# A change to a kernel

A Trainium2 kernel in raw Bass. Each change is traced through the code before it is run; then its result is given, and at the end why.

## The inputs

From the reference program:

~~~python
kernel_name = 'mk_seq_preln_d1_jaxref_r4_0fe826'
_drawn_inputs = setup_inputs
def setup_inputs(seed: int=0):
    np.random.seed(seed)
    _w = jnp.asarray
    def _L0_attn_setup():
        import jax, jax.numpy as jnp
        import numpy as np
        N_HEADS = 16
        key = jax.random.key(seed)
        ks = jax.random.split(key, 6)
        B, C, E = (2, 512, 256)
        s = 1.0 / np.sqrt(E)
        return {'x': jax.random.normal(ks[0], (B, C, E), jnp.float32), 'Wq': jax.random.normal(ks[1], (E, E), jnp.float32) * s, 'Wk': jax.random.normal(ks[2], (E, E), jnp.float32) * s, 'Wv': jax.random.normal(ks[3], (E, E), jnp.float32) * s, 'Wo': jax.random.normal(ks[4], (E, E), jnp.float32) * s, 'bo': jnp.zeros((E,), jnp.float32)}
    _L0_attn_in = _L0_attn_setup()
    def _L0_ffn_setup():
        import jax, jax.numpy as jnp
        import numpy as np
        BLOCK_SIZE = 32
        FP6_E2M3_MAX = 7.5
        def _build_fp6_e2m3_grid():
            vals = set()
            for bits in range(64):
                s = bits >> 5 & 1
                e = bits >> 3 & 3
                m = bits & 7
                v = m / 8.0 if e == 0 else (1.0 + m / 8.0) * 2.0 ** (e - 1)
                vals.add(-v if s else v)
            return np.array(sorted(vals), dtype=np.float32)
        _GRID = jnp.asarray(_build_fp6_e2m3_grid())
        def _nearest_on_grid(x, grid):
            idx = jnp.clip(jnp.searchsorted(grid, x), 0, grid.shape[0] - 1)
            idx_lo = jnp.maximum(idx - 1, 0)
            v_hi = grid[idx]
            v_lo = grid[idx_lo]
            return jnp.where(jnp.abs(x - v_lo) <= jnp.abs(x - v_hi), v_lo, v_hi)
        def _mx_quantize(t, eps=1e-30):
            rows, K = t.shape
            blocks = t.reshape(rows, K // BLOCK_SIZE, BLOCK_SIZE)
            scales = jnp.maximum(jnp.max(jnp.abs(blocks), axis=-1) / FP6_E2M3_MAX, eps)
            q = _nearest_on_grid(blocks / scales[..., None], _GRID)
            return (q, scales)
        key = jax.random.key(seed)
        k1, k2, k3 = jax.random.split(key, 3)
        x = jax.random.normal(k1, (8, 2048, 256), dtype=jnp.float32)
        weight = jax.random.normal(k2, (256, 256), dtype=jnp.float32) * 0.02
        bias = jax.random.normal(k3, (256,), dtype=jnp.float32) * 0.02
        return {'x': x, 'weight': weight, 'bias': bias}
    _L0_ffn_in = _L0_ffn_setup()
    _d = {'L0_attn_x': _L0_attn_in['x'], 'L0_attn_Wq': _L0_attn_in['Wq'], 'L0_attn_Wk': _L0_attn_in['Wk'], 'L0_attn_Wv': _L0_attn_in['Wv'], 'L0_attn_Wo': _L0_attn_in['Wo'], 'L0_attn_bo': _L0_attn_in['bo'], 'L0_ffn_weight': _L0_ffn_in['weight'], 'L0_ffn_bias': _L0_ffn_in['bias']}
    _x0 = _d['L0_attn_x']
    _d['L0_attn_x'] = jax.random.normal(jax.random.fold_in(jax.random.key(seed), 1), (4, 2048, 256), dtype=_x0.dtype)
    del _x0
    return _d
def setup_inputs(seed=0):
    import zlib
    import numpy as np
    out = dict(_drawn_inputs(seed))
    spreads = {'L0_attn_bo': (0.0, 0.1)}
    factors = {'L0_ffn_bias': 2.938}
    for name, (base, spread) in spreads.items():
        noise = np.random.default_rng([zlib.crc32(name.encode()), seed]).standard_normal(out[name].shape)
        drawn = base * np.exp(spread * noise) if base else spread * noise
        out[name] = jnp.asarray(drawn.astype(out[name].dtype))
    for name, factor in factors.items():
        out[name] = (out[name] * factor).astype(out[name].dtype)
    return out
~~~

## The kernel

This version passes the check below. Parts that the changes do not touch are left out, as marked.

~~~python
import concourse.bass as bass
from concourse import mybir
from contextlib import ExitStack
F32 = mybir.dt.float32
BF16 = mybir.dt.bfloat16
I32 = mybir.dt.int32
ALU = mybir.AluOpType
ACT = mybir.ActivationFunctionType
AX = mybir.AxisListType
P = 128
B, C, E = 4, 2048, 256
H, D = 16, 16
HG = 4
NG = B * H // HG
CHUNK = 512
NCH = B * C // CHUNK
TILES = CHUNK // P
QC = C // CHUNK
KB = C // P
EH = E // P
LEVELS = 3
ROWS = 6 * D
# ... lines 23 to 32 left out
STEPS = [(qc, kb) for qc in reversed(range(QC)) for kb in range(TILES * (qc + 1))]
NS = len(STEPS)
ENDS = [s for s, (qc, kb) in enumerate(STEPS) if kb == TILES * (qc + 1) - 1]
# ... lines 36 to 49 stand in the diff
    ctx_scratch = nc.dram_tensor("ctx_scratch", [B, QC, H // HG, P, TILES * HG * D], F32, kind="Internal").ap()
    x_dram = x.rearrange("b (n j p) e -> (b n) p j e", p=P, j=TILES)
    out_dram = out.rearrange("b (n j p) e -> (b n) p j e", p=P, j=TILES)
    with ExitStack() as stack:
        def sbuf(name, shape, dt=F32):
            return stack.enter_context(nc.sbuf_tensor(name, [P] + shape, dt))
        def sem(name):
            return stack.enter_context(nc.semaphore(name))
        ident = sbuf("ident", [P])
        identb = sbuf("identb", [P], BF16)
        maskb = sbuf("maskb", [P], BF16)
        zerob = sbuf("zerob", [CHUNK], BF16)
        eps = sbuf("eps", [1])
# ... lines 63 to 73 left out
        moments = sbuf("moments", [TILES, 2])
        deviation = sbuf("deviation", [TILES])
# ... lines 76 to 84 left out
        xn = [view(TILES * E).rearrange("p (j e) -> p j e", j=TILES) for u in range(2)]
        xnT = [view(EH * CHUNK).rearrange("p (e n) -> p e n", e=EH) for u in range(2)]
        rest = [view(CHUNK) for m in range(4)]
        parts = [[view(LEVELS * CHUNK // 2).bitcast(BF16).rearrange("p (l n) -> p l n", l=LEVELS)
                  for m in range(4)] for u in range(2)]
        v_out = [view(H // HG * TILES * HG * VW).rearrange("p (g j h d) -> p g j h d", g=H // HG, j=TILES, h=HG)
                 for u in range(2)]
        k_rows = [sbuf(f"k_rows{u}", [HG, C], BF16) for u in range(2)]
        q_rows = [sbuf(f"q_rows{u}", [HG, C], BF16) for u in range(2)]
# ... lines 94 to 106 left out
        xdT = view(EH * CHUNK).rearrange("p (e n) -> p e n", e=EH)
# ... lines 108 to 113 left out
        xd = [view(TILES * E).rearrange("p (j e) -> p j e", j=TILES) for u in range(2)]
# ... lines 115 to 119 left out
        bank = [stack.enter_context(nc.psum_tensor(f"bank{i}", [P, CHUNK], F32)) for i in range(4)]
        score_bank = [stack.enter_context(nc.psum_tensor(f"scores{i}", [P, 2, CHUNK], F32)) for i in range(2)]
        max_bank = bank[0:2]
# ... lines 123 to 132 left out
        xn_ready = sem("xn_ready")
        xn_turned = sem("xn_turned")
        xnT_ready = sem("xnT_ready")
        proj_ready = sem("proj_ready")
        high_ready = sem("high_ready")
        rest_ready = sem("rest_ready")
        mid_ready = sem("mid_ready")
        low_ready = sem("low_ready")
        qk_stored = [sem(f"qk_stored{u}") for u in range(2)]
        v_ready = sem("v_ready")
        v_copied = sem("v_copied")
        v_stored = [sem(f"v_stored{u}") for u in range(2)]
        kq_loaded = [[sem(f"kq_loaded{u}_{c}") for c in range(QC)] for u in range(2)]
# ... lines 146 to 148 left out
        piece_ready = sem("piece_ready")
        piece_used = sem("piece_used")
# ... lines 151 to 153 left out
        scores_ready = sem("scores_ready")
        probs_ready = sem("probs_ready")
        probs_masked = sem("probs_masked")
        values_done = sem("values_done")
        acc_copied = sem("acc_copied")
        acc_turned = sem("acc_turned")
        ctx_ready = sem("ctx_ready")
        den_inverted = sem("den_inverted")
        ctx_stored = [sem(f"ctx_stored{u}") for u in range(2)]
# ... lines 163 to 168 left out
        var2_ready = sem("var2_ready")
        dev2_ready = sem("dev2_ready")
# ... lines 171 to 174 left out
        xd_ready = sem("xd_ready")
        xd_turned = sem("xd_turned")
        xdT_ready = sem("xdT_ready")
        ffn_ready = sem("ffn_ready")
        y_ready = sem("y_ready")
        y_stored = [sem(f"y_stored{u}") for u in range(2)]
        wf_ready = sem("wf_ready")
        wf_turned = sem("wf_turned")
# ... lines 183 to 200 stand in the diff
            with eng.Fori(0, NG // 2 - 1) as i:
                body(i * 2, i, 0, False, False)
                body(i * 2 + 1, i, 1, False, False)
            i = NG // 2 - 1
            body(2 * i, i, 0, True, False)
# ... lines 206 to 211 stand in the diff
            sp.dma_start(bias_o[0:1, :], bo.rearrange("(a n) -> a n", a=1)).then_inc(weights_loaded, 16)
            sp.dma_start(bias_f[0:1, :], bf.rearrange("(a n) -> a n", a=1)).then_inc(weights_loaded, 16)
            def load_store(new, old):
                if new:
                    n, half, u = new
                    if not first_use(new):
                        wait_alone(sp, xn_ready, n - 1)
                    sp.dma_start(x_in[u][:, :, :], x_dram[bass.ds(n, 1), :, :, :].rearrange("a p j e -> (a p) j e")
                                 ).then_inc(x_loaded[u], 16)
                if old:
                    n, half, u = old
                    for m in range(4):
                        wait_alone(sp, low_ready, n * 4 + m + 1)
                        sp.dma_start(
                            qk_scratch[m // 2, :, (m % 2) * P:(m % 2 + 1) * P, bass.ds(n * CHUNK, CHUNK)]
                            .rearrange("l p n -> p l n"), parts[u][m]).then_inc(qk_stored[u], 16)
                    wait_alone(sp, v_copied, n * 2 + 2)
                    sp.dma_start(
                        v_scratch.rearrange("b c g p n -> (b c) p g n")[bass.ds(n, 1), :, :, :]
                        .rearrange("a p g n -> (a p) g n"),
# ... lines 232 to 239 stand in the diff
                batch_tokens = (g // QC) * C + c * CHUNK
                head_row = (g % QC) * HG * D
                for which, rows, stack_ in ((0, q_rows, Q_STACK), (1, k_rows, K_STACK)):
# ... lines 243 to 262 left out
            wait_alone(sp, rows_ready, 1)
            load_max_rows(0)
            def feed(g, half, u, last_pair, last):
                def refill(j):
                    if not last_pair:
# ... lines 268 to 274 stand in the diff
                        ctx_out[j % 2][:, :, :, :].rearrange("p j h d -> p (j h d)")).then_inc(ctx_stored[j % 2], 16)
# ... lines 276 to 278 left out
                store_ctx(1)
# ... lines 280 to 297 stand in the diff
                        wait_alone(sp, mid_x_ready, n - 1)
                        wait_alone(sp, ctx_turned, n - 1)
                    sp.dma_start(x_in[u][:, :, :], x_dram[bass.ds(n, 1), :, :, :].rearrange("a p j e -> (a p) j e")
                                 ).then_inc(x_again[u], 16)
                    for g in range(H // HG):
                        src = ctx_scratch.rearrange("b c g p n -> (b c) g p n")[bass.ds(n, 1), g, :, :]
                        sp.dma_start(ctx_in[u][:, :, g * HG * D:(g + 1) * HG * D],
# ... lines 305 to 316 stand in the diff
            nc.gpsimd.memset(maskb[:, :], 0.0)
            nc.gpsimd.memset(identb[:, :], 0.0).then_inc(const_step, 1)
# ... lines 319 to 332 left out
            def mask(g, half, u, last_pair, last):
                for d, s in enumerate(DIAGONAL):
                    qc, kb = STEPS[s]
                    j = kb - TILES * qc
                    wait_alone(pool, probs_ready, (g * NS + s) * 2 + 2)
                    tri = probs[s % 2][:, :, j * P:(j + 1) * P]
                    nc.gpsimd.affine_select(out=tri, in_=tri, compare_op=ALU.is_ge, fill=0.0, base=0,
# ... lines 340 to 350 stand in the diff
                    pool.wait_ge(odd_chain, n + 1)
# ... lines 352 to 409 stand in the diff
                                             ACT.Exp, scale=SCALE).then_inc(probs_ready, 1)
# ... lines 411 to 417 stand in the diff
                    act.wait_ge(attn_ready, n)
                    nc.scalar.copy(ctxT, score_bank[0][:, :, :]).then_inc(ctxT_ready, 1)
# ... lines 420 to 433 stand in the diff
            nc.vector.memset(max_parts[:, :, :, :], LOWEST)
# ... lines 435 to 442 left out
            def chained(base, per, order):
                count = [0]
                def link_(instruction):
                    count[0] += 1
# ... lines 447 to 453 stand in the diff
                link(nc.vector.tensor_scalar(scale, amax, 1.0 / FP6_MAX, MIN_SCALE, ALU.mult, ALU.max))
# ... lines 455 to 477 left out
            nc.vector.tensor_copy(w_fT[:, :, :], score_bank[1][:, :, 0:E]).then_inc(wfT_ready, 1)
            for u in range(2):
                nc.vector.memset(v_out[u][:, :, :, :, D:VW], 1.0)
            nc.vector.memset(ones_row[0:1, :], 1.0).then_inc(ones_ready, 1)
# ... lines 482 to 490 stand in the diff
                    link_(ins)
                    dve.sem_inc(waits_passed, 1)
# ... lines 493 to 498 stand in the diff
                        dve.wait_ge(xn_turned, n - 1)
                    for j in range(TILES):
                        ins = nc.vector.tensor_scalar(xn[u][:, j, :], x_in[u][:, j, :], moments[:, j, 0:1],
# ... lines 502 to 514 stand in the diff
            base_b = links_a
# ... lines 516 to 527 stand in the diff
                dve.wait_ge(rows_turned, group)
                link_(nc.vector.tensor_scalar(neg_max[:, 0, :], maxima[:, :], -1.0, None, ALU.mult))
# ... lines 530 to 534 left out
            def copy_rows(group, loaded):
# ... lines 536 to 539 left out
                nc.vector.tensor_copy(max_rows[0:HG * KB, 1, :],
                                      turn_bank[0:HG * KB, :].bitcast(BF16)[:, P:2 * P]).then_inc(rows_ready, 1)
            for n4 in range(NP * HG):
                take_piece(0, n4)
            split_maxima(0)
# ... lines 545 to 578 stand in the diff
                        "p a (j e) -> p (a j) e", e=E), in1=x_in[u][:, :, :], op=ALU.add))
                    for j in range(TILES):
                        ins = nc.vector.bn_stats(stats[:, j, :], x_mid[u][:, j, :])
                    ins.then_inc(mid_x_ready, 1)
                    wait_alone(dve, mid_x_ready, n + 1)
                    for j in range(TILES):
                        ins = nc.vector.bn_aggr(moments[:, j, :], stats[:, j, :])
                    ins.then_inc(var2_ready, 1)
                    dve.wait_ge(dev2_ready, n + 1)
                    link_(nc.vector.reciprocal(inv_dev[:, :], deviation[:, :]))
                    dve.wait_ge(xd_ready, n)
                    for j in range(TILES):
                        ins = nc.vector.tensor_scalar(xn2[:, j, :], x_mid[u][:, j, :], moments[:, j, 0:1],
                                                      inv_dev[:, j:j + 1], ALU.subtract, ALU.mult)
# ... lines 593 to 607 stand in the diff
                    nc.vector.tensor_tensor(out=even_sum, in0=flat, in1=lo_round, op=ALU.add).then_inc(round_ready, 1)
                    dve.wait_ge(round_ready, n + 1)
                    link_(nc.vector.tensor_tensor(out=even_sum, in0=even_sum, in1=lo_round, op=ALU.subtract))
# ... lines 611 to 617 stand in the diff
            pe.wait_ge(weights_loaded, 16 * NW)
            pe.wait_ge(wf_ready, 1)
            for o in range(EH):
                for e in range(EH):
                    ins = nc.tensor.transpose(score_bank[1][:, e, o * P:(o + 1) * P], w_f[:, o, e * P:(e + 1) * P],
                                              ident[:, :])
# ... lines 624 to 638 stand in the diff
                    for m in range(4):
                        if not (isinstance(n, int) and n == 0 and m < 2):
                            pe.wait_ge(rest_ready, n * 4 + m - 1)
                        w = (w_q, w_k)[m // 2]
                        for e in range(EH):
# ... lines 644 to 649 stand in the diff
                        for j in range(2):
                            for e in range(EH):
                                t = 2 * j2 + j
                                ins = nc.tensor.matmul(bank[2 + j2][:, j * E:(j + 1) * E],
                                                       xnT[u][:, e, t * P:(t + 1) * P], w_v[:, e, :],
                                                       start=(e == 0), stop=(e == EH - 1))
                        ins.then_inc(v_ready, 1)
            chunk_steps(pe, stage_a)
            pe.wait_ge(xnT_ready, NCH)
            pe.wait_ge(rest_ready, 4 * NCH)
# ... lines 660 to 699 stand in the diff
                if s in DIAGONAL:
                    pe.wait_ge(probs_masked, g * len(DIAGONAL) + DIAGONAL.index(s) + 1)
# ... lines 702 to 754 stand in the diff
                for a in range(2):
                    nc.tensor.matmul(banks[a], ones_row[0:1, :], bias[0:1, None, :].broadcast_to([1, 2, E]),
                                     start=True, stop=False)
                    for j in range(2):
                        for e in range(EH):
                            t = 2 * a + j
# ... lines 761 to 793 stand in the diff
# ... lines 794 to 799 left out
    for name in _INS:
        a = np.ascontiguousarray(inputs[name])
        arrays[f"in_{name}"] = a
        args.append(nc.dram_tensor(f"in_{name}", a.shape, mb.dt.from_np(a.dtype), kind="ExternalInput").ap())
# ... lines 804 to 807 left out
~~~

## The check

Each version is built for the chip and then run in the instruction-level simulator with its race detector on. The run must end, and the outputs must be finite and agree with the reference within bounds. A version can fail by a data race, a semaphore race, a deadlock, NaN or inf, wrong values, a read of memory that it has not written, or a refusal by the build. The simulator fills memory that was never written with NaN and refuses most reads of bytes that still belong to an earlier tile.

## Change 1, to the kernel above

~~~diff
--- before.py
+++ after.py
@@ -36,14 +36,34 @@
 DIAGONAL = [s for s, (qc, kb) in enumerate(STEPS) if kb >= TILES * qc]
 PIECES = [(t, c) for t in range(KB) for c in range(t // TILES + 1)]
 NP = len(PIECES)
-MAX_FIRST, MAX_LAST = 2, 33
 TURN_LAG = 2
 KQ_DMAS = 12
+MAX_FIRST, MAX_LAST = 2, 34
 MAX_ROWS_STEP = 36
-def pieces_at(s):
-    span = MAX_LAST - MAX_FIRST + 1
-    at = lambda n: min(max(n - MAX_FIRST, 0), span) * NP // span
-    return range(at(s), at(s + 1))
+def step_width(s):
+    qc, kb = STEPS[s]
+    return CHUNK - max(kb - TILES * qc, 0) * P
+def piece_width(n4):
+    t, c = PIECES[n4 // HG]
+    return CHUNK if c < t // TILES else (t % TILES + 1) * P
+def first_of_chunk(n4):
+    t, c = PIECES[n4 // HG]
+    return n4 % HG == 0 and t % TILES == 0 and c == 0
+def spread_pieces():
+    room = [step_width(s) if MAX_FIRST <= s <= MAX_LAST else 0 for s in range(NS)]
+    cost = [piece_width(n4) + 64 for n4 in range(NP * HG)]
+    at, done, n4 = [], 0, 0
+    for s in range(NS):
+        limit = sum(room[:s + 1]) / sum(room) * sum(cost)
+        mine = []
+        while n4 < NP * HG and done + cost[n4] / 2 <= limit and room[s]:
+            mine.append(n4)
+            done += cost[n4]
+            n4 += 1
+        at.append(mine)
+    assert n4 == NP * HG
+    return at
+PIECES_AT = spread_pieces()
 def layer_kernel(nc, x, wq, wk, wv, wo, bo, wf, bf, out):
     qk_scratch = nc.dram_tensor("qk_scratch", [2, LEVELS, E, B * C], BF16, kind="Internal").ap()
     v_scratch = nc.dram_tensor("v_scratch", [B, QC, H // HG, P, TILES * HG * VW], F32, kind="Internal").ap()
@@ -183,18 +203,33 @@
         wfT_ready = sem("wfT_ready")
         block = stack.enter_context(nc.Block())
         NW = 7
+        started = [(values_done, 1), (acc_copied, 1), (acc_turned, 1), (ctx_ready, 1), (y_ready, 1), (ffn_ready, 1),
+                   (xdT_ready, 1)]
+        for u in range(2):
+            started += [(qk_stored[u], 16), (v_stored[u], 16), (ctx_stored[u], 16), (y_stored[u], 16)]
+        unit = {semaphore.name: n for semaphore, n in started}
+        def done(eng, semaphore, value):
+            eng.wait_ge(semaphore, value + unit[semaphore.name])
         def wait_alone(eng, semaphore, value):
             eng.wait_ge(semaphore, value)
             eng.sem_inc(waits_passed, 1)
+        def done_alone(eng, semaphore, value):
+            wait_alone(eng, semaphore, value + unit[semaphore.name])
         def chunk_steps(eng, step):
-            def ch(n, half, u):
-                return (n, half, u)
-            step(ch(0, 0, 0), None)
-            step(ch(1, 0, 1), ch(0, 0, 0))
+            step((0, 0, 0), None)
+            step((1, 0, 1), (0, 0, 0))
             with eng.Fori(0, NCH // 2 - 1) as i:
-                step(ch(i * 2 + 2, i + 1, 0), ch(i * 2 + 1, i, 1))
-                step(ch(i * 2 + 3, i + 1, 1), ch(i * 2 + 2, i + 1, 0))
-            step(None, ch(NCH - 1, NCH // 2 - 1, 1))
+                step((i * 2 + 2, i + 1, 0), (i * 2 + 1, i, 1))
+                step((i * 2 + 3, i + 1, 1), (i * 2 + 2, i + 1, 0))
+            step(None, (NCH - 1, NCH // 2 - 1, 1))
+        def chunk_steps3(eng, step):
+            step((0, 0, 0), None, None)
+            step((1, 0, 1), (0, 0, 0), None)
+            with eng.Fori(0, NCH // 2 - 1) as i:
+                step((i * 2 + 2, i + 1, 0), (i * 2 + 1, i, 1), (i * 2, i, 0))
+                step((i * 2 + 3, i + 1, 1), (i * 2 + 2, i + 1, 0), (i * 2 + 1, i, 1))
+            step(None, (NCH - 1, NCH // 2 - 1, 1), (NCH - 2, NCH // 2 - 1, 0))
+            step(None, None, (NCH - 1, NCH // 2 - 1, 1))
         def first_use(chunk):
             return isinstance(chunk[1], int) and chunk[1] == 0
         def groups(eng, body):
@@ -206,6 +241,8 @@
             body(2 * i + 1, i, 1, True, True)
         @block.sync
         def _(sp):
+            for semaphore, n in started:
+                sp.sem_inc(semaphore, n)
             for w_sb, w in ((w_q, wq), (w_k, wk), (w_v, wv), (w_o, wo)):
                 sp.dma_start(w_sb[:, :, :], w.rearrange("(e p) n -> p e n", p=P)).then_inc(weights_loaded, 16)
             sp.dma_start(w_f[:, :, :], wf.rearrange("(e p) n -> p e n", p=P)).then_inc(weights_loaded, 16)
@@ -232,8 +269,8 @@
                         v_out[u].rearrange("p g j h d -> p g (j h d)")).then_inc(v_stored[u], 16)
             chunk_steps(sp, load_store)
             for u in range(2):
-                wait_alone(sp, qk_stored[u], 64 * NCH // 2)
-                wait_alone(sp, v_stored[u], 16 * NCH // 2)
+                done_alone(sp, qk_stored[u], 64 * NCH // 2)
+                done_alone(sp, v_stored[u], 16 * NCH // 2)
             K_STACK = ((0, 3, 0, 1), (3, 2, 0, 1), (5, 1, 0, 1))
             Q_STACK = ((0, 3, 0, 0), (3, 2, 1, 0), (5, 1, 2, 0))
             def load_rows(g, half, u, c):
@@ -268,7 +305,7 @@
                         wait_alone(sp, scores_ready, (g * NS + ENDS[j] + 1) * 2)
                         load_rows(g + 2, half + 1, u, QC - 1 - j)
                 def store_ctx(j):
-                    wait_alone(sp, ctx_ready, g * QC + j + 1)
+                    done_alone(sp, ctx_ready, g * QC + j + 1)
                     sp.dma_start(
                         ctx_scratch[bass.ds(g // QC, 1), QC - 1 - j, bass.ds(g % QC, 1), :, :]
                         .rearrange("a g p n -> (a g p) n"),
@@ -280,18 +317,18 @@
                 refill(2)
                 if not last:
                     wait_alone(sp, rows_ready, g + 2)
-                    wait_alone(sp, scores_ready, g * NS * 2)
+                    wait_alone(sp, scores_ready, g * NS * 2 + 1)
                     load_max_rows(1 - u)
                 store_ctx(2)
                 refill(3)
                 if not last_pair:
-                    wait_alone(sp, values_done, g * NS + NS + 1)
+                    done_alone(sp, values_done, g * NS + NS + 1)
                     load_values(g + 2, u)
                 store_ctx(3)
             groups(sp, feed)
             for u in range(2):
-                wait_alone(sp, ctx_stored[u], 16 * NG * QC // 2)
-            def load_store_c(new, old):
+                done_alone(sp, ctx_stored[u], 16 * NG * QC // 2)
+            def load_store_c(new, middle, old):
                 if new:
                     n, half, u = new
                     if not first_use(new):
@@ -305,12 +342,12 @@
                                      src.rearrange("a p (j n) -> (a p) j n", j=TILES)).then_inc(ctx_loaded[u], 16)
                 if old:
                     n, half, u = old
-                    wait_alone(sp, y_ready, n + 1)
+                    done_alone(sp, y_ready, n + 1)
                     sp.dma_start(out_dram[bass.ds(n, 1), :, :, :].rearrange("a p j e -> (a p) j e"), y_out[u]
                                  ).then_inc(y_stored[u], 16)
-            chunk_steps(sp, load_store_c)
+            chunk_steps3(sp, load_store_c)
             for u in range(2):
-                wait_alone(sp, y_stored[u], 16 * NCH // 2)
+                done_alone(sp, y_stored[u], 16 * NCH // 2)
         @block.gpsimd
         def _(pool):
             nc.gpsimd.memset(ident[:, :], 0.0)
@@ -340,11 +377,11 @@
                                             pattern=[[0, HG], [1, P]], channel_multiplier=-1
                                             ).then_inc(probs_masked, 1)
             groups(pool, mask)
-            pool.wait_ge(values_done, NG * NS + 1)
+            done(pool, values_done, NG * NS + 1)
             pool.wait_ge(weights_loaded, 16 * NW)
-            def elementwise(new, old):
-                if new:
-                    n, half, u = new
+            def elementwise(new, middle, old):
+                if middle:
+                    n, half, u = middle
                     pool.wait_ge(round_ready, n + 1)
                     nc.gpsimd.tensor_tensor(out=odd_sum, in0=xn2.rearrange("p j e -> p (j e)"), in1=hi_round,
                                             op=ALU.add).then_inc(odd_chain, 1)
@@ -352,58 +389,66 @@
                     nc.gpsimd.tensor_tensor(out=odd_sum, in0=odd_sum, in1=hi_round, op=ALU.subtract
                                             ).then_inc(odd_ready, 1)
                     pool.wait_ge(grid_ready, n + 1)
-                    if not first_use(new):
+                    if not first_use(middle):
                         pool.wait_ge(xd_turned, n - 1)
                     nc.gpsimd.tensor_tensor(
                         out=xd[u].rearrange("p j (a b) -> p (j a) b", b=BLOCK),
                         in0=even_sum.rearrange("p (a b) -> p a b", b=BLOCK),
                         in1=block_scale[:, :, None].broadcast_to([P, NB, BLOCK]), op=ALU.mult
                     ).then_inc(xd_ready, 1)
-            chunk_steps(pool, elementwise)
+            chunk_steps3(pool, elementwise)
         @block.scalar
         def _(act):
             act.wait_ge(ones_ready, 1)
             def stage_a(new, old):
-                if new:
+                def deviations():
                     n, half, u = new
                     act.wait_ge(var_ready, n + 1)
                     nc.scalar.activation(deviation[:, :], moments[:, :, 1], ACT.Sqrt, bias=eps[:, 0:1]
                                          ).then_inc(dev_ready, 1)
-                if old:
-                    n, half, u = old
-                    def high(m):
-                        act.wait_ge(proj_ready, n * 4 + m + 1)
-                        act.wait_ge(qk_stored[u], half * 64)
-                        nc.scalar.copy(parts[u][m][:, 0, :], bank[m % 2][:, :]).then_inc(high_ready, 1)
-                    def middle(m):
-                        act.wait_ge(rest_ready, n * 4 + m + 1)
-                        nc.scalar.copy(parts[u][m][:, 1, :], rest[m]).then_inc(mid_ready, 1)
+                def high(m):
+                    n, half, u = old
+                    act.wait_ge(proj_ready, n * 4 + m + 1)
+                    done(act, qk_stored[u], half * 64)
+                    nc.scalar.copy(parts[u][m][:, 0, :], bank[m % 2][:, :]).then_inc(high_ready, 1)
+                def middle(m):
+                    n, half, u = old
+                    act.wait_ge(rest_ready, n * 4 + m + 1)
+                    nc.scalar.copy(parts[u][m][:, 1, :], rest[m]).then_inc(mid_ready, 1)
+                if old:
                     high(0)
+                if new:
+                    deviations()
+                if old:
                     high(1)
-                    for m in range(4):
-                        middle(m)
-                        if m + 2 < 4:
-                            high(m + 2)
+                    middle(0)
+                    high(2)
+                    middle(1)
+                    high(3)
+                    middle(2)
+                    middle(3)
+                if new:
+                    n, half, u = new
+                    act.wait_ge(xn_turned, n + 1)
+                    nc.scalar.copy(xnT[u], score_bank[0][:, :, :]).then_inc(xnT_ready, 1)
+                if old:
+                    n, half, u = old
                     for j in range(2):
                         act.wait_ge(v_ready, n * 2 + j + 1)
-                        act.wait_ge(v_stored[u], half * 16)
+                        done(act, v_stored[u], half * 16)
                         nc.scalar.copy(
                             v_out[u][:, :, 2 * j:2 * j + 2, :, 0:D],
                             bank[2 + j][:, :].rearrange("p (j g h d) -> p g j h d", j=2, g=H // HG, h=HG)
                         ).then_inc(v_copied, 1)
-                if new:
-                    n, half, u = new
-                    act.wait_ge(xn_turned, n + 1)
-                    nc.scalar.copy(xnT[u], score_bank[0][:, :, :]).then_inc(xnT_ready, 1)
             chunk_steps(act, stage_a)
             def copy_acc(cc, steps):
-                act.wait_ge(values_done, steps + 1)
-                act.wait_ge(acc_turned, cc)
+                done(act, values_done, steps + 1)
+                done(act, acc_turned, cc)
                 nc.scalar.copy(acc_sb[:, :], acc_bank[:, :]).then_inc(acc_copied, 1)
             def stage_b(g, half, u, last_pair, last):
                 for s, (qc, kb) in enumerate(STEPS):
                     a = max(kb - TILES * qc, 0) * P
-                    act.wait_ge(values_done, g * NS + s)
+                    done(act, values_done, g * NS + s)
                     for i in range(2):
                         act.wait_ge(scores_ready, (g * NS + s) * 2 + i + 1)
                         nc.scalar.activation(probs[s % 2][:, 2 * i:2 * i + 2, a:CHUNK], score_bank[i][:, :, a:CHUNK],
@@ -411,7 +456,12 @@
                     if s in ENDS:
                         copy_acc(g * QC + ENDS.index(s), g * NS + s + 1)
             groups(act, stage_b)
-            def stage_c(new, old):
+            def stage_c(new, middle, old):
+                if middle:
+                    n, half, u = middle
+                    act.wait_ge(var2_ready, n + 1)
+                    nc.scalar.activation(deviation[:, :], moments[:, :, 1], ACT.Sqrt, bias=eps[:, 0:1]
+                                         ).then_inc(dev2_ready, 1)
                 if new:
                     n, half, u = new
                     act.wait_ge(ctx_turned, n + 1)
@@ -420,14 +470,11 @@
                 if old:
                     n, half, u = old
                     act.wait_ge(xd_turned, n + 1)
-                    act.wait_ge(ffn_ready, n)
-                    nc.scalar.copy(xdT, score_bank[0][:, :, :]).then_inc(xdT_ready, 1)
-                if new:
-                    n, half, u = new
-                    act.wait_ge(var2_ready, n + 1)
-                    nc.scalar.activation(deviation[:, :], moments[:, :, 1], ACT.Sqrt, bias=eps[:, 0:1]
-                                         ).then_inc(dev2_ready, 1)
-            chunk_steps(act, stage_c)
+                    done(act, ffn_ready, n)
+                    for e in range(EH):
+                        ins = nc.scalar.copy(xdT[:, e, :], bank[2 + e][:, :])
+                    ins.then_inc(xdT_ready, 1)
+            chunk_steps3(act, stage_c)
         @block.vector
         def _(dve):
             nc.vector.memset(eps[:, :], EPS)
@@ -447,7 +494,7 @@
                     assert count[0] <= per
                     instruction.then_inc(vchain, 1)
                     dve.wait_ge(vchain, base + order * per + count[0])
-                return link_, count
+                return link_
             def quantise(t, lo, hi, even, odd, amax, scale, inv, blocks, link):
                 t3 = t.rearrange("p (a b) -> p a b", b=BLOCK)
                 link(nc.vector.tensor_reduce(amax, t3, AX.X, ALU.max, apply_absolute_value=True))
@@ -482,9 +529,16 @@
             PER_A = 2
             base_a = links[0]
             def stage_a(new, old):
+                def left(m):
+                    n, half, u = old
+                    dve.wait_ge(high_ready, n * 4 + m + 1)
+                    if not (isinstance(n, int) and n == 0):
+                        dve.wait_ge(low_ready, n * 4 + m - 3)
+                    nc.vector.tensor_tensor(out=rest[m], in0=bank[m % 2][:, :], in1=parts[u][m][:, 0, :],
+                                            op=ALU.subtract).then_inc(rest_ready, 1)
                 if new:
                     n, half, u = new
-                    link_, count = chained(base_a, PER_A, n)
+                    link_ = chained(base_a, PER_A, n)
                     dve.wait_ge(x_loaded[u], half * 16 + 16)
                     for j in range(TILES):
                         ins = nc.vector.bn_stats(stats[:, j, :], x_in[u][:, j, :])
@@ -493,6 +547,9 @@
                     for j in range(TILES):
                         ins = nc.vector.bn_aggr(moments[:, j, :], stats[:, j, :])
                     ins.then_inc(var_ready, 1)
+                if old:
+                    left(0)
+                if new:
                     dve.wait_ge(dev_ready, n + 1)
                     link_(nc.vector.reciprocal(inv_dev[:, :], deviation[:, :]))
                     if not first_use(new):
@@ -502,13 +559,8 @@
                                                       inv_dev[:, j:j + 1], ALU.subtract, ALU.mult)
                     ins.then_inc(xn_ready, 1)
                 if old:
-                    n, half, u = old
-                    for m in range(4):
-                        dve.wait_ge(high_ready, n * 4 + m + 1)
-                        if not (isinstance(n, int) and n == 0):
-                            dve.wait_ge(low_ready, n * 4 + m - 3)
-                        nc.vector.tensor_tensor(out=rest[m], in0=bank[m % 2][:, :], in1=parts[u][m][:, 0, :],
-                                                op=ALU.subtract).then_inc(rest_ready, 1)
+                    for m in range(1, 4):
+                        left(m)
             chunk_steps(dve, stage_a)
             links_a = base_a + PER_A * NCH
             PER_B = 4
@@ -516,12 +568,12 @@
             def take_piece(group, n4):
                 t, c = PIECES[n4 // HG]
                 h = n4 % HG
-                width = CHUNK if c < t // TILES else (t % TILES + 1) * P
+                width = piece_width(n4)
                 dve.wait_ge(piece_ready, group * (NP * HG) + n4 + 1)
                 return nc.vector.tensor_reduce(max_parts[:, h, t, c:c + 1], max_bank[n4 % 2][:, 0:width], AX.X,
                                                ALU.max).then_inc(piece_used, 1)
             def split_maxima(group):
-                link_, count = chained(base_b, PER_B, group)
+                link_ = chained(base_b, PER_B, group)
                 dve.wait_ge(piece_used, group * (NP * HG) + NP * HG)
                 link_(nc.vector.tensor_reduce(maxima[:, :], max_parts[:, :, :, :].rearrange("p h t c -> p (h t) c"),
                                               AX.X, ALU.max))
@@ -545,34 +597,33 @@
             copy_rows(0, None)
             def normalise(g, j):
                 turned = turn_bank[:, :].rearrange("p (j h d) -> p j h d", j=TILES, h=HG)
-                dve.wait_ge(acc_turned, g * QC + j + 1)
+                done(dve, acc_turned, g * QC + j + 1)
                 nc.vector.reciprocal(inv_den[:, :, :], turned[:, :, :, D]).then_inc(den_inverted, 1)
                 dve.wait_ge(den_inverted, g * QC + j + 1)
-                dve.wait_ge(ctx_stored[j % 2], (g * (QC // 2) + j // 2) * 16)
+                done(dve, ctx_stored[j % 2], (g * (QC // 2) + j // 2) * 16)
                 nc.vector.tensor_tensor(out=ctx_out[j % 2][:, :, :, :], in0=turned[:, :, :, 0:D],
                                         in1=inv_den[:, :, :, None].broadcast_to([P, TILES, HG, D]),
                                         op=ALU.mult).then_inc(ctx_ready, 1)
             def stage_b(g, half, u, last_pair, last):
                 for s in range(NS):
-                    for j, end in enumerate(ENDS[:-1]):
-                        if s == end + TURN_LAG:
-                            normalise(g, j)
                     if not last:
-                        for piece in pieces_at(s):
-                            for h in range(HG):
-                                take_piece(g + 1, piece * HG + h)
+                        for n4 in PIECES_AT[s]:
+                            take_piece(g + 1, n4)
                         if s == MAX_LAST:
                             split_maxima(g + 1)
                         if s == MAX_ROWS_STEP:
                             copy_rows(g + 1, (row_loaded[u], half * 48 + 48))
+                    for j, end in enumerate(ENDS[:-1]):
+                        if s == end + TURN_LAG:
+                            normalise(g, j)
                 normalise(g, QC - 1)
             groups(dve, stage_b)
             PER_C = 11
             base_c = base_b + PER_B * NG
-            def stage_c(new, old):
-                if new:
-                    n, half, u = new
-                    link_, count = chained(base_c, PER_C, n)
+            def stage_c(new, middle, old):
+                if middle:
+                    n, half, u = middle
+                    link_ = chained(base_c, PER_C, n)
                     dve.wait_ge(x_again[u], half * 16 + 16)
                     dve.wait_ge(attn_ready, n + 1)
                     link_(nc.vector.tensor_tensor(out=x_mid[u], in0=score_bank[1][:, :, :].rearrange(
@@ -593,15 +644,15 @@
                     link_(ins)
                 if old:
                     n, half, u = old
-                    dve.wait_ge(ffn_ready, n + 1)
-                    dve.wait_ge(y_stored[u], half * 16)
+                    done(dve, ffn_ready, n + 1)
+                    done(dve, y_stored[u], half * 16)
                     for a in range(2):
                         ins = nc.vector.tensor_tensor(out=y_out[u][:, 2 * a:2 * a + 2, :],
                                                       in0=bank[a][:, :].rearrange("p (j e) -> p j e", e=E),
                                                       in1=x_mid[u][:, 2 * a:2 * a + 2, :], op=ALU.add)
                     ins.then_inc(y_ready, 1)
-                if new:
-                    n, half, u = new
+                if middle:
+                    n, half, u = middle
                     flat = xn2.rearrange("p j e -> p (j e)")
                     quantise(flat, lo_round, hi_round, even_sum, odd_sum, block_max[:, :], block_scale[:, :],
                              inv_scale[:, :], NB, link_)
@@ -611,7 +662,7 @@
                     dve.wait_ge(odd_ready, n + 1)
                     nc.vector.tensor_tensor(out=even_sum, in0=even_sum, in1=odd_sum, op=ALU.min
                                             ).then_inc(grid_ready, 1)
-            chunk_steps(dve, stage_c)
+            chunk_steps3(dve, stage_c)
         @block.tensor
         def _(pe):
             pe.wait_ge(consts_ready, 1)
@@ -624,15 +675,6 @@
             ins.then_inc(wf_turned, 1)
             pe.wait_ge(ones_ready, 1)
             def stage_a(new, old):
-                if new:
-                    n, half, u = new
-                    pe.wait_ge(xn_ready, n + 1)
-                    pe.wait_ge(xnT_ready, n)
-                    for e in range(EH):
-                        for j in range(TILES):
-                            ins = nc.tensor.transpose(score_bank[0][:, e, j * P:(j + 1) * P],
-                                                      xn[u][:, j, e * P:(e + 1) * P], ident[:, :])
-                    ins.then_inc(xn_turned, 1)
                 if old:
                     n, half, u = old
                     pe.wait_ge(xnT_ready, n + 1)
@@ -644,6 +686,16 @@
                             ins = nc.tensor.matmul(bank[m % 2][:, :], w[:, e, (m % 2) * P:(m % 2 + 1) * P],
                                                    xnT[u][:, e, :], start=(e == 0), stop=(e == EH - 1))
                         ins.then_inc(proj_ready, 1)
+                if new:
+                    n, half, u = new
+                    pe.wait_ge(xn_ready, n + 1)
+                    for e in range(EH):
+                        for j in range(TILES):
+                            ins = nc.tensor.transpose(score_bank[0][:, e, j * P:(j + 1) * P],
+                                                      xn[u][:, j, e * P:(e + 1) * P], ident[:, :])
+                    ins.then_inc(xn_turned, 1)
+                if old:
+                    n, half, u = old
                     for j2 in range(2):
                         if not (isinstance(n, int) and n == 0):
                             pe.wait_ge(v_copied, n * 2 + j2 - 1)
@@ -660,40 +712,38 @@
             pe.wait_ge(v_copied, 2 * NCH)
             nc.tensor.matmul(acc_bank[:, :], zerob[:, 0:P], zerob[:, :], start=True, stop=True
                              ).then_inc(values_done, 1)
-            def max_piece(group, u, piece, wait_bank):
-                t, c = PIECES[piece]
+            def max_piece(group, u, n4, wait_bank=True):
+                t, c = PIECES[n4 // HG]
+                h = n4 % HG
                 diagonal = c == t // TILES
-                width = (t % TILES + 1) * P if diagonal else CHUNK
-                for h in range(HG):
-                    n4 = piece * HG + h
-                    if wait_bank or n4 >= 2:
-                        pe.wait_ge(piece_used, group * (NP * HG) + n4 - 1)
-                    dst = max_bank[n4 % 2]
-                    ins = nc.tensor.matmul(dst[:, 0:width], q_rows[u][0:ROWS, h, t * P:(t + 1) * P],
-                                           k_rows[u][0:ROWS, h, c * CHUNK:c * CHUNK + width],
-                                           start=True, stop=not diagonal)
-                    if diagonal:
-                        ins = nc.tensor.matmul(dst[:, width - P:width], identb[:, :], maskb[:, :],
-                                               start=False, stop=True)
-                    ins.then_inc(piece_ready, 1)
+                width = piece_width(n4)
+                if wait_bank or n4 >= 2:
+                    pe.wait_ge(piece_used, group * (NP * HG) + n4 - 1)
+                dst = max_bank[n4 % 2]
+                ins = nc.tensor.matmul(dst[:, 0:width], q_rows[u][0:ROWS, h, t * P:(t + 1) * P],
+                                       k_rows[u][0:ROWS, h, c * CHUNK:c * CHUNK + width],
+                                       start=True, stop=not diagonal)
+                if diagonal:
+                    ins = nc.tensor.matmul(dst[:, width - P:width], identb[:, :], maskb[:, :],
+                                           start=False, stop=True)
+                ins.then_inc(piece_ready, 1)
             def turn_maxima(group):
                 pe.wait_ge(neg_ready, group + 1)
                 flat = neg_max[:, :, :].rearrange("p l n -> p (l n)")
                 nc.tensor.transpose(turn_bank[:, :].bitcast(BF16)[:, 0:P], flat[:, 0:P], identb[:, :])
                 nc.tensor.transpose(turn_bank[0:HG * KB, :].bitcast(BF16)[:, P:2 * P], flat[:, P:P + HG * KB],
                                     identb[:, :]).then_inc(rows_turned, 1)
-            def scores(g, u, s, wait_probs=True):
+            def head_scores(g, u, s, h, wait_probs=True):
                 qc, kb = STEPS[s]
-                a = max(kb - TILES * qc, 0) * P
-                for h in range(HG):
-                    if h % 2 == 0 and wait_probs:
-                        pe.wait_ge(probs_ready, (g * NS + s) * 2 - 1 + h // 2)
-                    ins = nc.tensor.matmul(score_bank[h // 2][:, h % 2, a:CHUNK],
-                                           k_rows[u][0:ROWS + LEVELS, h, kb * P:(kb + 1) * P],
-                                           q_rows[u][0:ROWS + LEVELS, h, qc * CHUNK + a:(qc + 1) * CHUNK],
-                                           start=True, stop=True)
-                    if h % 2 == 1:
-                        ins.then_inc(scores_ready, 1)
+                a = CHUNK - step_width(s)
+                if h % 2 == 0 and wait_probs:
+                    pe.wait_ge(probs_ready, (g * NS + s) * 2 - 1 + h // 2)
+                ins = nc.tensor.matmul(score_bank[h // 2][:, h % 2, a:CHUNK],
+                                       k_rows[u][0:ROWS + LEVELS, h, kb * P:(kb + 1) * P],
+                                       q_rows[u][0:ROWS + LEVELS, h, qc * CHUNK + a:(qc + 1) * CHUNK],
+                                       start=True, stop=True)
+                if h % 2 == 1:
+                    ins.then_inc(scores_ready, 1)
             def values(g, u, s):
                 qc, kb = STEPS[s]
                 a = max(kb - TILES * qc, 0) * P
@@ -702,53 +752,56 @@
                 else:
                     pe.wait_ge(probs_ready, (g * NS + s) * 2 + 2)
                 if kb == 0:
-                    pe.wait_ge(acc_copied, g * QC + (QC - 1 - qc))
+                    done(pe, acc_copied, g * QC + (QC - 1 - qc))
                 for h in range(HG):
                     ins = nc.tensor.matmul(acc_bank[32 * h:32 * h + VW, a:CHUNK],
                                            v_in[u][:, kb, h * VW:(h + 1) * VW], probs[s % 2][:, h, a:CHUNK],
                                            start=(kb == 0), stop=(s in ENDS))
                 ins.then_inc(values_done, 1)
             def turn_acc(cc):
-                pe.wait_ge(acc_copied, cc + 1)
-                pe.wait_ge(ctx_ready, cc)
+                done(pe, acc_copied, cc + 1)
+                done(pe, ctx_ready, cc)
                 for j in range(TILES):
                     ins = nc.tensor.transpose(turn_bank[:, j * P:(j + 1) * P], acc_sb[:, j * P:(j + 1) * P],
                                               ident[:, :])
                 ins.then_inc(acc_turned, 1)
-            for piece, (t, c) in enumerate(PIECES):
-                if t % TILES == 0 and c == 0:
-                    pe.wait_ge(kq_loaded[0][t // TILES], KQ_DMAS * 16)
-                max_piece(0, 0, piece, False)
+            for n4 in range(NP * HG):
+                if first_of_chunk(n4):
+                    pe.wait_ge(kq_loaded[0][PIECES[n4 // HG][0] // TILES], KQ_DMAS * 16)
+                max_piece(0, 0, n4, wait_bank=False)
             turn_maxima(0)
             pe.wait_ge(row_loaded[0], 48)
-            scores(0, 0, 0, wait_probs=False)
+            for h in range(HG):
+                head_scores(0, 0, 0, h, wait_probs=False)
             def stage_b(g, half, u, last_pair, last):
                 pe.wait_ge(v_loaded[u], half * 16 + 16)
                 for s in range(NS):
-                    if s + 1 < NS:
-                        scores(g, u, s + 1)
-                    elif not last:
+                    if s + 1 == NS and not last:
                         pe.wait_ge(row_loaded[1 - u], (half + u) * 48 + 48)
-                        scores(g + 1, 1 - u, 0)
+                    pieces = [] if last else PIECES_AT[s]
+                    for h in range(HG):
+                        if s + 1 < NS:
+                            head_scores(g, u, s + 1, h)
+                        elif not last:
+                            head_scores(g + 1, 1 - u, 0, h)
+                        for n4 in pieces[h * len(pieces) // HG:(h + 1) * len(pieces) // HG]:
+                            if first_of_chunk(n4):
+                                pe.wait_ge(kq_loaded[1 - u][PIECES[n4 // HG][0] // TILES],
+                                           (half + u) * (KQ_DMAS * 16) + KQ_DMAS * 16)
+                            max_piece(g + 1, 1 - u, n4)
                     for j, end in enumerate(ENDS[:-1]):
                         if s == end + TURN_LAG:
                             pe.wait_ge(rows_ready, g + 2 if s > MAX_ROWS_STEP and not last else g + 1)
                             turn_acc(g * QC + j)
-                    if not last:
-                        for piece in pieces_at(s):
-                            t, c = PIECES[piece]
-                            if t % TILES == 0 and c == 0:
-                                pe.wait_ge(kq_loaded[1 - u][t // TILES], (half + u) * (KQ_DMAS * 16) + KQ_DMAS * 16)
-                            max_piece(g + 1, 1 - u, piece, True)
-                        if s == MAX_ROWS_STEP:
-                            pe.wait_ge(ctx_ready, g * QC + 2)
-                            turn_maxima(g + 1)
+                    if s == MAX_ROWS_STEP and not last:
+                        done(pe, ctx_ready, g * QC + 2)
+                        turn_maxima(g + 1)
                     values(g, u, s)
                 if not last:
                     pe.wait_ge(rows_ready, g + 2)
                 turn_acc(g * QC + QC - 1)
             groups(pe, stage_b)
-            pe.wait_ge(ctx_ready, NG * QC)
+            done(pe, ctx_ready, NG * QC)
             pe.wait_ge(probs_ready, 2 * NG * NS)
             pe.wait_ge(wfT_ready, 1)
             def linear(banks, xT, w, bias):
@@ -761,33 +814,36 @@
                             ins = nc.tensor.matmul(banks[a][:, j * E:(j + 1) * E], xT[:, e, t * P:(t + 1) * P],
                                                    w[:, e, :], start=False, stop=(j == 1 and e == EH - 1))
                 return ins
-            def stage_c(new, old):
+            def stage_c(new, middle, old):
                 if new:
                     n, half, u = new
                     pe.wait_ge(ctx_loaded[u], half * 64 + 64)
-                    if not (isinstance(n, int) and n == 0):
-                        pe.wait_ge(xdT_ready, n - 1)
                     for e in range(EH):
                         for j in range(TILES):
                             ins = nc.tensor.transpose(score_bank[0][:, e, j * P:(j + 1) * P],
                                                       ctx_in[u][:, j, e * P:(e + 1) * P], ident[:, :])
                     ins.then_inc(ctx_turned, 1)
+                if old:
+                    n, half, u = old
+                    pe.wait_ge(xd_ready, n + 1)
+                    done(pe, xdT_ready, n)
+                    for e in range(EH):
+                        for j in range(TILES):
+                            ins = nc.tensor.transpose(bank[2 + e][:, j * P:(j + 1) * P],
+                                                      xd[u][:, j, e * P:(e + 1) * P], ident[:, :])
+                    ins.then_inc(xd_turned, 1)
+                if new:
+                    n, half, u = new
                     pe.wait_ge(ctxT_ready, n + 1)
                     pe.wait_ge(mid_x_ready, n)
                     linear([score_bank[1][:, 0, :], score_bank[1][:, 1, :]], ctxT, w_o, bias_o
                            ).then_inc(attn_ready, 1)
                 if old:
                     n, half, u = old
-                    pe.wait_ge(xd_ready, n + 1)
-                    for e in range(EH):
-                        for j in range(TILES):
-                            ins = nc.tensor.transpose(score_bank[0][:, e, j * P:(j + 1) * P],
-                                                      xd[u][:, j, e * P:(e + 1) * P], ident[:, :])
-                    ins.then_inc(xd_turned, 1)
-                    pe.wait_ge(xdT_ready, n + 1)
-                    pe.wait_ge(y_ready, n)
+                    done(pe, xdT_ready, n + 1)
+                    done(pe, y_ready, n)
                     linear([bank[0][:, :], bank[1][:, :]], xdT, w_fT, bias_f).then_inc(ffn_ready, 1)
-            chunk_steps(pe, stage_c)
+            chunk_steps3(pe, stage_c)
 _INS = ["L0_attn_x", "L0_attn_Wq", "L0_attn_Wk", "L0_attn_Wv", "L0_attn_Wo", "L0_attn_bo", "L0_ffn_weight",
         "L0_ffn_bias"]
 def kernel(**inputs):
~~~

### Trace

1. Hunks in order.
- Piece schedule: `MAX_LAST` 33→34, `step_width`, `piece_width`, `first_of_chunk`, `PIECES_AT`.
- Semaphores: `started`, `done` and `done_alone` bias 7 compute semaphores by 1, and `qk_stored`, `v_stored`, `ctx_stored`, `y_stored` by 16.
- `chunk_steps3` gives phase C three stages.
- SP: the start increments, biased waits, `scores_ready` threshold +1.
- Pool: phase C work moves to `middle`.
- ACT: stage_a reordered. stage_c does the deviation first and reads `bank[2+e]`.
- DVE: `left(0)` moved before the `dev_ready` wait, pieces before `normalise`, stage_c split into middle and old.
- PE: stage_a is proj, transpose, V. stage_b interleaves heads with single pieces. stage_c puts xd transposes in banks 2 and 3.

2. Piece list. NS = 16+12+8+4 = 40, ENDS = 15, 27, 35, 39, and NP = 4·(1+2+3+4) = 40, so there are 160 pieces. `room` is nonzero for s = 2..34. At s=34 the ratio is exactly 1 and the test is `done + cost/2 <= limit`, so the last piece is placed and `assert n4 == NP * HG` holds. `split_maxima` at s=34 follows the pieces of s=34 on DVE. The slices `h*len//4` cover every piece once, in order, so PE and DVE agree on the sequence.

3. Are the biased waits consistent? `values_done` gets 1 from SP, 1 from the zero matmul, then one per step. `done(act, values_done, g*NS + s)` asks g·40+s+1, which means the zero matmul plus values through step s-2: the owner of `probs[s % 2]` has finished. `copy_acc` asks steps+2, so values of the END step are done. `acc_copied`, `acc_turned`, `ctx_ready`, `y_ready`, `ffn_ready` and `xdT_ready` are waited on only through `done` or `done_alone` in the printed lines. The omitted SP lines 276 to 278 cannot be inspected; `store_ctx` itself carries the biased wait.

4. Can a different increment meet such a wait? SP issues its increments before the weight DMAs. PE waits `weights_loaded` 16·7 before any transpose, and the biased compute counters are raised later still, downstream of PE. For the stores, the first `qk_stored` DMA follows SP's own increment in SP's stream, and depends on ACT, Pool and DVE work that depends on PE. The first `done(act, qk_stored[u], 0)` asks 16, and the chunk's own store cannot start before that copy. For half 1 it asks 80 = 16+64, the full total of the four stores. No partial DMA count can reach it, since the next four stores depend on this wait.

5. The Trainium skill's DMA page asks that a DMA semaphore be dedicated and be 0 at first DMA use, with waits on multiples of 16. Here four families start at 16. All thresholds stay multiples of 16 and every wait asks for the full sum, so the arithmetic is sound. Whether a checker objects to the nonzero start is not shown by the printed lines; this stays as a residual risk.

6. Stage A on PE. Step k: proj of k-1 waits `xnT_ready` k, then transposes of k. The removed wait `xnT_ready, n` equals that wait, so `score_bank[0]` is free. ACT writing `xnT[u]` for k waits `xn_turned` k+1; those transposes follow V of k-2 in PE's program order, and matmuls complete in order, so the readers of `xnT[u]` have finished.

7. Does stage A cycle? At step k ACT `high(0)` needs proj 0 of k-1, which needs `xnT_ready` k from ACT step k-1. DVE `left(0)` needs that high. ACT then gives `dev_ready`, DVE gives `xn_ready` k+1, then `left(1)`. PE proj 2 needs `rest_ready` of `left(0)`, and proj 3 that of `left(1)`. Transposes of k then run, ACT copies `xnT`, PE runs V, and ACT copies V. ACT reaches the `xnT` copy after `middle(3)`, which needs `left(3)` and `high(3)`, both upstream of it. PE at V needs only `v_copied` n·2-1 and n·2, where n·2-1 is the previous chunk's first half. No cycle. First step: only new; last step: only old; both run straight.

8. `moments` in stage A: ACT reads after `var_ready`; DVE rewrites only after it has passed `dev_ready` in the previous step. `rest[m]` keeps its `low_ready` n·4+m-3 wait. `chained` now returns one value, and all printed callers take one.

9. Stage B. PE at step s issues head scores and pieces, then turn_acc at 17, 29, 37, or turn_maxima at 36. DVE does pieces, then split or copy, then normalise. Both have pieces ahead of the turn, so the mutual waits are met in the same order. Max bank reuse waits `piece_used` group·160+n4-1. `head_scores` for even h waits `probs_ready` 2(g·40+s)-1+h/2; odd h follows on the same engine. `turn_bank`: turn_maxima waits ctx_ready g·4+2 biased, and turn_acc at 37 waits `rows_ready` g+2.

10. `load_max_rows(1 - u)` now waits g·80+1 scores. PE issues the first score pair of group g in group g-1's last step, or before the loop for g=0, so the value is reachable and stronger than before. `kq_loaded` chunk 0 for g+1 is issued by `refill(3)` in feed g-1, before `store_ctx(3)`, hence reachable at s=2 of group g.

11. `chunk_steps3` indices, NCH=16. New covers 0,1, then 2..15; middle covers 0, then 1..14, then 15; old covers 0..13 in the loop, then 14, 15. Halves: old (2i, i, 0) waits `y_stored` 16i+16, right. Middle (2i+1, i, 1) waits `x_again` 16i+16, right. With middle n=1 in the loop, Pool waits `xd_turned` ≥ 0; xd[1] has no earlier owner in phase C, so no `xd_turned` wait is missing.

12. Stage C banks. New transposes overwrite `score_bank[0]`; the removed `xdT_ready` wait guarded shared use that has moved away. ACT's ctxT copy of k-1 is covered by PE's earlier `ctxT_ready` wait in step k-1. Banks 2 and 3: `done(pe, xdT_ready, n)` ensures both copies of n-1 landed, as the increment is on the last ACT copy. At n=0, `ctx_ready` 64 biased covers the last attention reader. `xdT` reuse waits `ffn_ready` n; banks 0 and 1 wait `y_ready` n. Copies are [128,512] F32 on both sides, which is legal for ScalarE from PSUM.

13. Does stage C cycle? Step k: DVE middle k-1 needs `attn_ready` k, given in PE step k-1. ACT needs `var2_ready` k, then gives ctxT. PE needs `xd_ready` k-1 from Pool step k-1, then `mid_x_ready` k from DVE step k. DVE's y for k-2 waits ffn at the end of PE step k, which needs xdT from ACT and y of k-3. Every edge goes earlier. `x_mid[u]` of k-1 and k-2 differ in u; xn2 and even_sum are guarded by `xd_ready` n before reuse. SP loads x_in after `mid_x_ready` n-1 and ctx_in after `ctx_turned` n-1.

14. Weighing. No printed line gives a failure. The riskiest new access is the xd transpose into `bank[2 + e]`, closed by `done(pe, xdT_ready, n)` and `done(pe, ctx_ready, NG * QC)`. The residual risks are the nonzero DMA semaphores and the omitted view layout. The forecast is a pass.

Verdict before the run: it passes the check (chance of passing: 84 in 100).

### Result

The version passed the check.

## Why change 1 passed

A near version deadlocked:

~~~text
DeadlockException: Deadlock detected!
simulate(): machine quiescent with 13 timeline(s) still parked — deadlock:
  Core 0: PE waits for DVE, DVE waits for PE.
  The program has branches, so an instruction said to be still to come may never run.
  Core 0: PE is stuck at I-7242 (Matmult, kernel.py:723): piece_used (Sem137) is 239 and must be >= 240. DVE I-3873 (TensorReduce, kernel.py:573) adds 1 on each pass of its loop, and DVE is stuck in that loop at I-4191; 479 more instructions would add to it.
[cut]
~~~

From that version to this one:

~~~diff
--- before.py
+++ after.py
@@ -607,7 +607,4 @@
             def stage_b(g, half, u, last_pair, last):
                 for s in range(NS):
-                    for j, end in enumerate(ENDS[:-1]):
-                        if s == end + TURN_LAG:
-                            normalise(g, j)
                     if not last:
                         for n4 in PIECES_AT[s]:
@@ -617,4 +614,7 @@
                         if s == MAX_ROWS_STEP:
                             copy_rows(g + 1, (row_loaded[u], half * 48 + 48))
+                    for j, end in enumerate(ENDS[:-1]):
+                        if s == end + TURN_LAG:
+                            normalise(g, j)
                 normalise(g, QC - 1)
             groups(dve, stage_b)
~~~

Change 1 makes PE issue `max_piece` before `turn_acc` in a step; the previous kernel had `turn_acc` first. `max_piece` waits `piece_used` at `group * (NP * HG) + n4 - 1`, so with two max banks the third piece of a step needs DVE to have taken the first. DVE must therefore take the step's pieces before `normalise`, which waits for that step's `acc_turned`. The passing version does this: the `take_piece` loop stands above the `normalise` loop.

The near version has the two loops the other way round. At s = 17 (15 + `TURN_LAG`) DVE enters `normalise(0, 0)` first. Recounting `spread_pieces`, steps up to 16 hold n4 = 0 to 78, and step 17 holds 79 to 84. For group 1, `piece_used` stands at 160 + 79 = 239. PE fills both banks with 79 and 80, and n4 = 81 needs 160 + 81 - 1 = 240, exactly the message's numbers. PE never reaches `turn_acc`. The message does not name DVE's wait; it is likely `done(dve, acc_turned, g * QC + j + 1)`.

The kernel before the change had DVE's `normalise` first too, but matched by PE's `turn_acc` before its pieces. The rule, that each engine runs its stream in order and two streams with mutual waits must be ordered so that the waits close no cycle, comes from the code and the message.

The trace in hindsight. The forecast was right. Step 9 decided it: "Both have pieces ahead of the turn, so the mutual waits are met in the same order". It did not run a step's pieces by hand, so the 239 against 240 case was not shown. 

Step 14 ranked the xd transpose into `bank[2 + e]` as riskiest; the near run shows that the DVE order was a real hazard. Step 12's claim that `ctx_ready` covers the last attention reader of those banks rests on left-out lines, since the assignments of `acc_bank` and `turn_bank` are not printed.

The result settles step 5's doubt for this check only: store semaphores starting at 16 were accepted. The Trainium skill's DMA page still asks for 0 at first DMA use; on a chip this is not run.

To carry over. When a change reorders two kinds of work on one engine that another engine serves through a two-bank exchange and a separate semaphore, compare both streams within one step. Count whether the producer can finish its pieces before the consumer reaches the other wait.
